# A change to a kernel

A Trainium2 kernel in raw Bass. Each change is traced through the code before it is run; then its result is given, and at the end why.

## The inputs

From the reference program:

~~~python
kernel_name = 'mk_pixart_seq_d4_seqx_r8_3824c5'
~~~

The reference program's inputs, by name, type and shape:

~~~text
x: float32 [16, 256, 128]
cond_1024: float32 [16, 128]
ctx_1024: float32 [16, 1601, 128]
L0_xcond_W_mod: float32 [128, 768]
L0_xcond_b_mod: float32 [768]
L0_xcond_W_qkv: float32 [128, 384]
L0_xcond_b_qkv: float32 [384]
L0_xcond_W_proj: float32 [128, 128]
L0_xcond_b_proj: float32 [128]
L0_xcond_W_qc: float32 [128, 128]
L0_xcond_b_qc: float32 [128]
L0_xcond_W_kvc: float32 [128, 256]
L0_xcond_b_kvc: float32 [256]
L0_xcond_W_cproj: float32 [128, 128]
L0_xcond_b_cproj: float32 [128]
L0_xcond_W_mlp1: float32 [128, 512]
L0_xcond_b_mlp1: float32 [512]
L0_xcond_W_mlp2: float32 [512, 128]
L0_xcond_b_mlp2: float32 [128]
L1_xcond_ln_gamma: float32 [128]
L1_xcond_ln_beta: float32 [128]
L1_xcond_Wq: float32 [128, 128]
L1_xcond_Wk: float32 [128, 128]
L1_xcond_Wv: float32 [128, 128]
L1_xcond_router_W: float32 [384, 3]
L1_xcond_router_b: float32 [3]
L1_xcond_e_w1: float32 [3, 384, 256]
L1_xcond_e_b1: float32 [3, 256]
L1_xcond_e_w2: float32 [3, 256, 128]
L1_xcond_e_b2: float32 [3, 128]
L1_xcond_gate_w1: float32 [384, 128]
L1_xcond_gate_b1: float32 [128]
L1_xcond_gate_w2: float32 [128, 128]
L1_xcond_gate_b2: float32 [128]
L1_xcond_out_w: float32 [128, 128]
L1_xcond_out_b: float32 [128]
L2_xcond_Wq: float32 [128, 128]
L2_xcond_bq: float32 [128]
L2_xcond_Wkv: float32 [128, 256]
L2_xcond_bkv: float32 [256]
L2_xcond_Wp: float32 [128, 128]
L2_xcond_bp: float32 [128]
L2_xcond_Wss_q: float32 [128, 256]
L2_xcond_bss_q: float32 [256]
L2_xcond_Wss_kv: float32 [128, 256]
L2_xcond_bss_kv: float32 [256]
L3_xcond_adaln_w: float32 [128, 768]
L3_xcond_adaln_b: float32 [768]
L3_xcond_qkv_w: float32 [128, 384]
L3_xcond_qkv_b: float32 [384]
L3_xcond_sa_proj_w: float32 [128, 128]
L3_xcond_sa_proj_b: float32 [128]
L3_xcond_q_w: float32 [128, 128]
L3_xcond_q_b: float32 [128]
L3_xcond_kv_w: float32 [128, 256]
L3_xcond_kv_b: float32 [256]
L3_xcond_ca_proj_w: float32 [128, 128]
L3_xcond_ca_proj_b: float32 [128]
L3_xcond_fc1_w: float32 [128, 512]
L3_xcond_fc1_b: float32 [512]
L3_xcond_fc2_w: float32 [512, 128]
L3_xcond_fc2_b: float32 [128]
~~~

## The kernel

This version passes the check below. Parts that the changes do not touch are left out, as marked.

~~~python
from contextlib import ExitStack
from itertools import accumulate
import concourse.bass as bass
from concourse import mybir
F32 = mybir.dt.float32
BF16 = mybir.dt.bfloat16
I32 = mybir.dt.int32
ALU = mybir.AluOpType
ACT = mybir.ActivationFunctionType
AX = mybir.AxisListType
P = 128
B = 16
NQ = 256
QT = NQ // P
S = 1601
D = 128
H = 16
HD = D // H
PAIRS = H // 2
QUADS = H // 4
ROWS = 64
MAX_ROW = 62
K_PART = (0, 0, 0, 1, 1, 2)
Q_PART = (0, 1, 2, 0, 1, 0)
LAG = 2
RING_S = 3
RING_P0 = 8
MLP = 512
MC = MLP // P
GELU_SCALE, GELU_CUBE = 0.7978845608028654, 0.044715
def after(b, per, k):
    return b * per + k + 1
def wait(eng, sem, value):
    if isinstance(value, int) and value < 1:
        return
    eng.wait_ge(sem, value)
def wait_apart(eng, sem, value, met):
    if isinstance(value, int):
        wait(eng, sem, value)
        return
    value = eng.snap(eng.to_reg(value))
    eng.wait_ge(*met)
    eng.wait_ge(sem, value)
class Semaphores:
    def __init__(self, nc):
        self.nc, self.taken = nc, []
    def __enter__(self):
        return self
    def __call__(self, name):
        self.taken.append(self.nc.alloc_semaphore(name))
        return self.taken[-1]
    def __exit__(self, *_):
        self.nc.clear_and_free_semaphores(self.taken)
        self.nc.all_engine_barrier()
def column(t, c):
    return t[:, c:c + 1]
def has_before(b):
    return not (isinstance(b, int) and b == 0)
class Attention:
    def __init__(self, name, keys, x_src, x_dst, wq, wk, wv, wo, bq, bk, bv, bo, eps, ctx=None, ctx_ln=None,
                 q_cols=None, k_cols=None, gate=None, mlp=None, after=None):
        self.name, self.keys, self.x_src, self.x_dst = name, keys, x_src, x_dst
        self.wq, self.wk, self.wv, self.wo = wq, wk, wv, wo
        self.bq, self.bk, self.bv, self.bo = bq, bk, bv, bo
        self.eps = eps
        self.ctx = ctx
        self.ctx_ln = ctx_ln
        self.q_cols = q_cols
        self.k_cols = k_cols
        self.gate = gate
        self.mlp = mlp
        self.after = after
class Weights:
    pass
def chunks_of(n, most):
    k = -(-n // most)
    out, at = [], 0
    for i in range(k):
        w = (n - at) // (k - i) + (1 if (n - at) % (k - i) else 0)
        out.append((at, w))
        at += w
    return out
class Chain:
    def __init__(self, eng, sem, base):
        self.eng, self.sem, self.base, self.n = eng, sem, base, 0
    def __call__(self, ins):
        ins.then_inc(self.sem, 1)
        self.n += 1
    def join(self):
        self.eng.wait_ge(self.sem, self.base + self.n)
    def join_apart(self, met):
        wait_apart(self.eng, self.sem, self.base + self.n, met)
RSQRT_STEPS = 3
RSQRT_LINKS = 3 + 4 * RSQRT_STEPS
def rsqrt(eng, link, spread, var, y, t, eps):
    link(eng.tensor_scalar(var, spread, eps, None, ALU.add))
    link.join()
# ... lines 98 to 101 left out
    for _ in range(RSQRT_STEPS):
# ... lines 103 to 110 left out
RING_A = 2
RING_D = 3
RING_P = 6
K_ROWS = 48
SET_ROWS = 64
M_LEAD = 0.6
def spread(items, lo, hi, weight=None):
    weight = weight or [1.0] * len(items)
    total, at, out = sum(weight), 0.0, []
    for it, w in zip(items, weight):
        out.append((lo + (hi - lo) * (at + 0.5 * w) / total, it))
        at += w
    return out
def max_units(keys):
    if keys <= 256:
        return [[(qt, 0, keys, qt * keys) for qt in range(QT)]]
    out = [[(qt, at, 512, 0)] for qt in range(QT) for at in range(0, keys - keys % 512, 512)]
    tail = keys % 512
    out.append([(qt, keys - tail, tail, qt * tail) for qt in range(QT)])
    return out
class Stream:
    def __init__(self, key, keys, items, lead):
        self.key, self.keys, self.items, self.lead = key, keys, items, lead
        self.kt = -(-keys // P)
        self.last = keys - (self.kt - 1) * P
        self.has_ctx = items[0][0].ctx is not None
        self.units = max_units(keys)
        self.nseg = sum(1 for segs in self.units for s in segs if s[0] == 0)
        self.groups = [(0, min(8, self.kt))] + ([(8, self.kt - 8)] if self.kt > 8 else [])
        def before(count):
            return [0] + list(accumulate(count(spec) for spec, _ in items))
        self.cols_to = before(lambda spec: 1 if spec.q_cols or spec.k_cols else 0)
        self.norm_to = before(lambda spec: 1 if spec.ctx_ln else 0)
        self.mlp_to = before(lambda spec: 1 if spec.mlp else 0)
        self.res_to = before(lambda spec: 1 + (1 if spec.gate is not None else 0) + (2 if spec.mlp else 0))
        self.lin_to = before(lambda spec: 2 if spec.gate is not None else 1)
def body_plan(streams, late_x):
# ... lines 148 to 158 left out
    for m, (s, units, _, _) in enumerate(macros):
        main += [[(s, 0, t)] for t in units]
        costs += [1.0] * len(units)
        prev, _, vals, ends = macros[m - 1]
# ... lines 163 to 182 left out
        for pos, (_, off, m) in placed:
# ... lines 184 to 189 left out
    for s in streams:
        def at(pos, off, *tok):
            marks.append((pos, (s, off, tok)))
        at(0.000, 1, "kq")
        at(0.720, 0, "ldr")
        if s.has_ctx:
# ... lines 196 to 204 left out
                at(0.200, 2, "q")
            at(0.701, 3, "lda")
            at(0.705, 3, "ldc")
            for i in range(4):
                at(0.100 + 0.04 * i, 2, "cs", i)
            at(0.260, 2, "ca")
            at(0.360, 2, "ctx", 0)
            at(0.420, 2, "ctx", 1)
            at(0.470, 2, "k", 0)
            at(0.520, 2, "k", 1)
            at(0.090, 1, "v", 0)
            at(0.140, 1, "v", 1)
            at(0.050, -1, "o", 0)
# ... lines 218 to 242 left out
def stage_list(streams, late_x):
    plan = body_plan(streams, late_x)
    first = min(-3 - s.lead for s in streams)
    last = max(len(s.items) - s.lead for s in streams)
    out = []
    for b in range(first, last + 1):
        for s, off, tok in plan:
            i = b + off + s.lead
            if 0 <= i < len(s.items):
                spec = s.items[i][0]
                if tok[0] in ("cs", "ca") and not spec.ctx_ln:
                    continue
                if tok[0] == "lda" and not (spec.q_cols or spec.k_cols):
                    continue
                if tok[0] in ("ln2", "x2t", "h", "tanh", "gm", "fc2") and not spec.mlp:
                    continue
                out.append((tok, s, i))
    return out
ACT_RING = ("S", "T", "xt", "q", "ctx", "k", "v", "Rt", "ot", "proj", "x2t", "h", "fc2")
PE_WORK = {"S": 0.23, "T": 0.23, "V": 0.52, "M": 0.23, "xt": 0.37, "q": 0.6, "ctx": (1.02, 0.63), "k": (1.9, 1.22), "v": (1.98, 1.31), "Rt": 0.25,
           "o": 0.6, "ot": 0.37, "proj": 0.64, "x2t": 0.43, "h": 1.92, "fc2": 1.98}
ACT_WORK = {"S": 1.03, "T": 1.03, "oev": 0.39, "xt": 0.39, "q": 0.94, "ctx": (1.02, 0.65), "k": (1.05, 0.7), "v": (1.03, 0.86), "Rt": 0.37,
            "ot": 0.48, "proj": 0.38, "x2t": 0.59, "h": 1.9, "fc2": 0.38, "tanh": 1.05}
DVE_WORK = {"M": 1.26, "Rn": 1.15, "ln": 1.0, "ln2": 1.0, "cs": 0.9, "ca": 2.2, "gm": 1.21, "o": 0.65}
SELF_WORK = 0.5
LATENCY, SLACK = 0.2, 0.25
MAX_LATE, MAX_EARLY = 2, 12
class Clocks:
    def __init__(self):
        self.pe = self.act = self.dve = 0.0
        self.a_free, self.d_free = [0.0] * RING_A, [0.0] * RING_D
    def work(self, table, s, tok):
        w = table.get(tok[0], 0.0)
        if tok[0] in ("ctx", "k", "v"):
            return (w[tok[1]] if s.has_ctx else SELF_WORK) if w else 0.0
        return w
    def banks_free(self):
        return max(self.d_free[-RING_D], self.d_free[1 - RING_D])
# ... lines 281 to 304 left out
    def put(item):
        clocks.take(item[0], item[1])
        out.append(item)
# ... lines 308 to 310 left out
        tok, s, i = item
# ... lines 312 to 317 left out
        if tok[0] in ("S", "T", "V", "k", "v", "h", "fc2", "ctx", "q") and not late and clocks.banks_free() <= clocks.pe + SLACK:
# ... lines 319 to 326 left out
def attention_phase(nc, nm, streams, cols_d, rows_d, ident_d, late_x, fill_late):
    PROG = merge_maxima(stage_list(streams, late_x))
    na, nd, ns, nv, no, out_before, values_before = {}, {}, {}, {}, {}, {}, {}
    for tok, s, i in PROG:
        if tok[0] in ACT_RING:
# ... lines 332 to 337 left out
        if tok[0] in ("S", "T"):
# ... lines 339 to 349 left out
        for spec, _ in s.items:
            if spec not in specs:
                specs.append(spec)
    def last_value(unit):
        tok, key, i = unit
        return nv[("V", tok[1], 2 * tok[2] + 1 if tok[0] == "S" else last_keys[key]), key, i]
    def a_done(tok, s, i):
        return na[tok, s.key, i] + 1
    def last_score(s, i):
        return a_done(("T", QUADS - 1) if s.last < P else ("S", QUADS - 1, s.kt // 2 - 1, 1), s, i)
    with Semaphores(nc) as sems, ExitStack() as ctx:
        def sb(name, shape, dt=F32):
            return ctx.enter_context(nc.sbuf_tensor(f"{nm}_{name}", shape, dt))
        def sem(name):
            return sems(f"{nm}_{name}")
        aunit = [ctx.enter_context(nc.psum_tensor(f"{nm}_aunit{i}", [P, 1024], F32)) for i in range(RING_A)]
        dbank = [ctx.enter_context(nc.psum_tensor(f"{nm}_dbank{i}", [P, 512], F32)) for i in range(RING_D)]
        obank = ctx.enter_context(nc.psum_tensor(f"{nm}_obank", [P, 512], F32))
        NC = cols_d.shape[2]
# ... lines 369 to 372 left out
        for j, spec in enumerate(specs):
# ... lines 374 to 384 left out
        for s in streams:
# ... lines 386 to 406 left out
            if s.norm_to[-1]:
                s.cstats, s.cagg = sb(f"{m}_cstats", [P, s.kt, 6]), sb(f"{m}_cagg", [P, s.kt, 2])
                s.cs_v, s.cs_y, s.cs_m = (sb(f"{m}_{n}", [P, s.kt]) for n in ("cs_v", "cs_y", "cs_m"))
            if s.mlp_to[-1]:
# ... lines 411 to 415 left out
                s.x2a, s.x2 = sb(f"{m}_x2a", [P, QT, D]), sb(f"{m}_x2", [P, QT, D])
            s.filled, s.zeroed = sem(f"{m}_filled"), sem(f"{m}_zeroed")
            s.fills = 6 if s.last == P else 10
            s.x_in, s.a_cols, s.c_in = sem(f"{m}_x_in"), sem(f"{m}_a_cols"), sem(f"{m}_c_in")
            s.ln_st, s.ln_p, s.x_ln = sem(f"{m}_ln_stats"), sem(f"{m}_ln_small"), sem(f"{m}_x_ln")
            s.c_st, s.c_p, s.c_ln = sem(f"{m}_ctx_stats"), sem(f"{m}_ctx_small"), sem(f"{m}_c_ln")
            s.q_r, s.q_mid, s.q_sp = sem(f"{m}_q_rest"), sem(f"{m}_q_mid"), sem(f"{m}_q_split")
            s.k_hi, s.k_r, s.k_mid, s.k_sp = sem(f"{m}_k_high"), sem(f"{m}_k_rest"), sem(f"{m}_k_mid"), sem(f"{m}_k_split")
            s.q_st, s.k_st = sem(f"{m}_q_stacked"), sem(f"{m}_k_stacked")
            s.m_neg, s.m_bf, s.m_hl = sem(f"{m}_max_neg"), sem(f"{m}_max_bf"), sem(f"{m}_max_hi_lo")
            s.m_st = [sem(f"{m}_max_stacked0"), sem(f"{m}_max_stacked1")]
            s.d_den = sem(f"{m}_denominators")
            s.x_res, s.d_lin, s.d_x1 = sem(f"{m}_x_res"), sem(f"{m}_d_lin"), sem(f"{m}_d_x1")
# ... lines 429 to 437 left out
        N_CONSTS = 1 + sum(8 + (4 if spec.mlp else 0) for spec in specs)
        @block.sync
        def _(sp):
            def const(dst, src, slow=False):
                sp.dma_start(dst, src, allow_slow_non_contiguous=slow).then_inc(consts, 16)
            def col(v):
                return v.rearrange("(c p) -> p c", p=P)
            def rows(v):
                return v.rearrange("(o n) -> o n", o=1).to_broadcast([P, D])
# ... lines 447 to 460 left out
            for tok, s, i in PROG:
                k, (spec, n), w = tok[0], s.items[i], i % 2
                if k == "ldx":
# ... lines 464 to 466 left out
                    wait(sp, s.x_ln, i * QT)
                    sp.dma_start(s.xin[:], spec.x_src[n].rearrange("(t p) d -> p t d", p=P)).then_inc(s.x_in, 16)
                elif k == "lda":
                    if i:
# ... lines 471 to 474 left out
                elif k == "ldc":
                    if i:
                        sp.wait_ge(a_full, a_done(("ctx", len(s.groups) - 1), s, i - 1))
                    src, kt = spec.ctx[n], s.kt
                    sp.dma_start(s.cin[:, 0:kt - 1, :], src[0:(kt - 1) * P, :].rearrange("(t p) d -> p t d", p=P)).then_inc(s.c_in, 16)
                    sp.dma_start(s.cin[0:s.last, kt - 1, :], src[(kt - 1) * P:s.keys, :]).then_inc(s.c_in, 16)
                elif k == "kq":
                    sp.wait_ge(s.filled, s.fills)
                    if i >= 2:
                        sp.wait_ge(a_full, last_score(s, i - 2))
                    sp.wait_ge(s.q_sp, i + 1)
                    for t in range(6):
                        for par in range(2):
# ... lines 488 to 500 left out
                elif k == "ldr":
                    wait(sp, s.d_x1, i)
                    wait(sp, s.d_x2, s.mlp_to[i])
                    sp.dma_start(s.xres[:], spec.x_src[n].rearrange("(t p) d -> p t d", p=P)).then_inc(s.x_res, 16)
                    if spec.gate is not None:
                        sp.dma_start(s.gate[:], rows_d[n][spec.gate:spec.gate + 1, :].to_broadcast([P, D])).then_inc(s.x_res, 16)
                    if spec.mlp:
                        sp.dma_start(s.dcols[:], cols_d[n]).then_inc(s.x_res, 16)
                        sp.dma_start(s.dgate[:], rows_d[n][spec.mlp["gate"]:spec.mlp["gate"] + 1, :].to_broadcast([P, D])).then_inc(s.x_res, 16)
                elif k == "st":
                    dst = spec.x_dst[n].rearrange("(t p) d -> p t d", p=P)
                    if spec.mlp:
                        sp.wait_ge(s.d_x2, s.mlp_to[i] + 1)
                        sp.dma_start(dst, s.x2[:]).then_inc(s.x_out, 16)
                    else:
                        sp.wait_ge(s.d_x1, i + 1)
                        sp.dma_start(dst, s.x1[:]).then_inc(s.x_out, 16)
            for s in streams:
                sp.wait_ge(s.x_out, 16 * len(s.items))
        @block.vector
        def _(dve):
            def fill(s):
                dve.memset(s.kst[0][:], 1.0).then_inc(s.filled, 1)
                full = s.kt - 1 if s.last < P else s.kt
                for i in range(2):
                    dve.memset(s.vaug[i][:, 0:full], 1.0).then_inc(s.filled, 1)
                    if s.last < P:
                        dve.memset(s.vaug[i][0:SET_ROWS, full], 1.0).then_inc(s.filled, 1)
                        dve.memset(s.vaug[i][SET_ROWS:P, full], 0.0).then_inc(s.zeroed, 1)
                if s.last < P:
                    dve.wait_ge(s.zeroed, 2)
                    for i in range(2):
                        dve.memset(s.vaug[i][SET_ROWS:s.last, full], 1.0).then_inc(s.filled, 1)
            dve.memset(obank[:], 0.0).then_inc(ones_set, 1)
            for s in streams:
                if s.norm_to[-1]:
                    dve.memset(s.cagg[:], 0.0)
                if s.key not in fill_late:
                    fill(s)
            dve.memset(one[:], 1.0)
            dve.wait_ge(consts, 16 * N_CONSTS)
            for spec in specs:
                w = spec.w
                for dst, src in ((w.wqp, w.wq), (w.wkp, w.wk)):
                    for par in range(2):
                        dve.tensor_copy(dst[:, par * ROWS:(par + 1) * ROWS].rearrange("p (d b) -> p d b", b=PAIRS),
                                        src.rearrange("p (b par d) -> p par d b", par=2, d=HD)[:, par])
                if spec.mlp:
                    dve.tensor_scalar(w.b1_half[:], w.b1[:], 0.5, None, ALU.mult)
                for i in range(2):
                    for par in range(2):
# ... lines 552 to 560 left out
            for tok, s, i in PROG:
                k, (spec, n) = tok[0], s.items[i]
                if k == "M":
# ... lines 564 to 567 left out
                    for par in range(2):
                        N = nd[tok, s.key, i, par]
# ... lines 570 to 587 left out
                elif k == "ln":
                    dve.wait_ge(s.x_in, (i + 1) * 16)
                    wait(dve, s.x_ln, i * QT)
                    for t in range(QT):
                        dve.bn_stats(s.stats[:, t, :], s.xin[:, t, :]).then_inc(s.ln_st, 1)
                    dve.wait_ge(s.ln_st, 2 * QT * i + QT)
                    for t in range(QT):
                        dve.bn_aggr(s.agg[:, t, :], s.stats[:, t, :]).then_inc(s.ln_st, 1)
                elif k == "cs":
                    if tok[1] == 0:
                        dve.wait_ge(s.c_in, (i + 1) * 32)
                    for t in range(s.kt):
                        if t * 4 // s.kt == tok[1]:
                            rows = s.last if t == s.kt - 1 else P
                            dve.bn_stats(s.cstats[0:rows, t, :], s.cin[0:rows, t, :]).then_inc(s.c_st, 1)
                elif k == "ca":
                    j = s.norm_to[i]
                    dve.wait_ge(s.c_st, 2 * s.kt * j + s.kt)
                    wait(dve, s.c_ln, j * s.kt)
                    for t in range(s.kt):
                        rows = s.last if t == s.kt - 1 else P
                        dve.bn_aggr(s.cagg[0:rows, t, :], s.cstats[0:rows, t, :]).then_inc(s.c_st, 1)
                elif k == "o":
                    qt, N = tok[1], nd[tok, s.key, i]
                    dve.wait_ge(d_full, N + 1)
                    if i:
# ... lines 614 to 636 left out
        def _(act):
            act.wait_ge(consts, 16 * N_CONSTS)
            act.wait_ge(biases, 3)
            for tok, s, i in PROG:
                k, (spec, n) = tok[0], s.items[i]
                w = spec.w
                if k in ACT_RING:
                    N = na[tok, s.key, i]
# ... lines 645 to 660 left out
                elif k == "xt":
# ... lines 662 to 664 left out
                    if spec.q_cols:
                        act.wait_ge(s.a_cols, 16 * (s.cols_to[i] + 1))
                        act.activation(s.xmt[:], src[:, 0:NQ], ACT.Identity, bias=column(s.acols, spec.q_cols[1]),
                                       scale=column(s.acols, spec.q_cols[0])).then_inc(a_free, 1)
                    else:
                        act.activation(s.xmt[:], src[:, 0:NQ], ACT.Identity).then_inc(a_free, 1)
# ... lines 671 to 675 left out
                elif k == "ctx":
# ... lines 677 to 682 left out
                    if spec.k_cols:
                        act.wait_ge(s.a_cols, 16 * (s.cols_to[i] + 1))
                        act.activation(dst, src[:, 0:width], ACT.Identity, bias=column(s.acols, spec.k_cols[1]),
                                       scale=column(s.acols, spec.k_cols[0])).then_inc(a_free, 1)
                    else:
                        act.activation(dst, src[:, 0:width], ACT.Identity).then_inc(a_free, 1)
# ... lines 689 to 722 left out
                elif k == "x2t":
                    act.wait_ge(a_full, N + 1)
                    act.wait_ge(s.x_res, s.res_to[i + 1] * 16)
                    act.activation(s.x2t[:], src[:, 0:NQ], ACT.Identity, bias=column(s.dcols, spec.mlp["cols"][1]),
                                   scale=column(s.dcols, spec.mlp["cols"][0])).then_inc(a_free, 1)
                elif k == "h":
                    act.wait_ge(a_full, N + 1)
# ... lines 730 to 741 left out
        def _(pool):
            def fill(s):
                for i in range(2):
                    pool.memset(s.qst[i][:], 0.0).then_inc(s.filled, 1)
                pool.memset(s.kst[1][:], 1.0).then_inc(s.filled, 1)
# ... lines 747 to 750 left out
            for tok, s, i in PROG:
                k, (spec, n) = tok[0], s.items[i]
                w = spec.w
                if k == "ln":
                    pool.wait_ge(s.ln_st, 2 * QT * (i + 1))
                    pool.tensor_scalar(s.rs_v[:], s.agg[:, :, 1], spec.eps, None, ALU.add).then_inc(s.ln_p, 1)
                    pool.tensor_scalar(s.rs_m[:], s.agg[:, :, 0], -1.0, None, ALU.mult).then_inc(s.ln_p, 1)
                    pool.wait_ge(s.ln_p, 3 * i + 2)
                    pool.tensor_tensor(s.rs_y[:], s.rs_v[:], mhalf[:, 0:QT], ALU.pow).then_inc(s.ln_p, 1)
                    pool.wait_ge(s.ln_p, 3 * i + 3)
                    if i:
                        pool.wait_ge(a_full, a_done(("xt",), s, i - 1))
                    for t in range(QT):
                        pool.tensor_scalar(s.xn[:, t, :], s.xin[:, t, :], s.rs_m[:, t:t + 1], s.rs_y[:, t:t + 1], ALU.add, ALU.mult).then_inc(s.x_ln, 1)
                elif k == "ca":
                    j = s.norm_to[i]
                    pool.wait_ge(s.c_st, 2 * s.kt * (j + 1))
                    pool.tensor_scalar(s.cs_v[:], s.cagg[:, :, 1], spec.ctx_ln, None, ALU.add).then_inc(s.c_p, 1)
                    pool.tensor_scalar(s.cs_m[:], s.cagg[:, :, 0], -1.0, None, ALU.mult).then_inc(s.c_p, 1)
                    pool.wait_ge(s.c_p, 3 * j + 2)
                    pool.tensor_tensor(s.cs_y[:], s.cs_v[:], mhalf[:, 0:s.kt], ALU.pow).then_inc(s.c_p, 1)
                    pool.wait_ge(s.c_p, 3 * j + 3)
                    for t in range(s.kt):
                        rows = s.last if t == s.kt - 1 else P
# ... lines 775 to 799 left out
                elif k == "proj":
# ... lines 801 to 804 left out
                    if spec.gate is not None:
                        pool.tensor_tensor(s.x1a[:], s.x1a[:], s.gate[:].unsqueeze(1).to_broadcast([P, QT, D]), ALU.mult).then_inc(s.d_lin, 1)
                        pool.wait_ge(s.d_lin, s.lin_to[i] + 2)
                    wait(pool, s.d_x2, s.mlp_to[i])
# ... lines 809 to 811 left out
                elif k == "ln2":
                    j = s.mlp_to[i]
                    pool.wait_ge(s.ln2_st, 2 * QT * (j + 1))
                    pool.tensor_scalar(s.r2_v[:], s.ag2[:, :, 1], spec.mlp["eps"], None, ALU.add).then_inc(s.ln2_p, 1)
                    pool.tensor_scalar(s.r2_m[:], s.ag2[:, :, 0], -1.0, None, ALU.mult).then_inc(s.ln2_p, 1)
                    pool.wait_ge(s.ln2_p, 3 * j + 2)
                    pool.tensor_tensor(s.r2_y[:], s.r2_v[:], mhalf[:, 0:QT], ALU.pow).then_inc(s.ln2_p, 1)
# ... lines 819 to 846 left out
        def _(pe):
# ... lines 848 to 855 left out
            for tok, s, i in PROG:
                k, (spec, n), b2 = tok[0], s.items[i], i % 2
                w = spec.w
                if k in ACT_RING:
                    N = na[tok, s.key, i]
# ... lines 861 to 926 left out
                elif k == "ctx":
                    t0, cnt = s.groups[tok[1]]
                    if not spec.ctx_ln:
                        pe.wait_ge(s.c_in, (i + 1) * 32)
                    for t in range(t0, t0 + cnt):
                        rows = s.last if t == s.kt - 1 else P
                        if spec.ctx_ln:
                            pe.wait_ge(s.c_ln, s.norm_to[i] * s.kt + t + 1)
                        ins = pe.transpose(dst[:, (t - t0) * P:(t - t0) * P + rows], s.cin[0:rows, t, :], ident[0:rows, 0:rows])
                    ins.then_inc(a_full, 1)
# ... lines 937 to 985 left out
N_COLS = 19
N_ROWS = 5
ROUTER_ROW = 4
EXPERTS = 3
RH = 256
L0_COLS, L2_COLS, L3_COLS, L1_COLS = 0, 4, 8, 12
def modulation(nc, w, cols_d, rows_d, ident_d):
    with Semaphores(nc) as sems, ExitStack() as ctx:
        def sb(name, shape, dt=F32):
            return ctx.enter_context(nc.sbuf_tensor(f"mod_{name}", shape, dt))
        def sem(name):
            return sems(f"mod_{name}")
# ... lines 998 to 1010 left out
        cols, rows = sb("cols", [P, B, N_COLS]), sb("rows", [B, N_ROWS, D])
        tbank = ctx.enter_context(nc.psum_tensor("mod_t", [P, 512], F32))
        cbank = ctx.enter_context(nc.psum_tensor("mod_c", [P, 512], F32))
        rbank = [ctx.enter_context(nc.psum_tensor(f"mod_r{i}", [P, 512], F32)) for i in range(2)]
# ... lines 1015 to 1037 left out
        def _(sp):
            for dst, src, slow in loads:
                sp.dma_start(dst, src, allow_slow_non_contiguous=slow).then_inc(loaded, 16)
            sp.wait_ge(moved, N_COLS + 3)
            sp.dma_start(cols_d.rearrange("b p c -> p b c"), cols[:]).then_inc(out, 16)
            sp.dma_start(rows_d, rows[:]).then_inc(out, 16)
            sp.wait_ge(out, 32)
        @block.scalar
        def _(act):
            act.wait_ge(loaded, 16 * len(loads))
            act.activation(half[:], cond[:], ACT.Copy, scale=0.5).then_inc(made, 1)
            act.wait_ge(made, 1)
            act.activation(tanh_[:], half[:], ACT.Tanh).then_inc(made, 1)
        @block.vector
        def _(dve):
            dve.memset(ones[:], 1.0).then_inc(ready, 1)
            dve.memset(rows[:], 0.0).then_inc(ready, 1)
            dve.wait_ge(made, 2)
            dve.scalar_tensor_tensor(out=silu[:], in0=tanh_[:], scalar=1.0, in1=half[:], op0=ALU.add, op1=ALU.mult).then_inc(made, 1)
            dve.wait_ge(turned, 1)
            dve.tensor_copy(silu_t[:], tbank[:, 0:B])
            dve.tensor_copy(cond_t[:], tbank[:, B:2 * B]).then_inc(turned, 1)
            dve.wait_ge(products, 1)
            for c, (_, bias, _, op, by) in enumerate(columns):
                dve.tensor_scalar(cols[:, :, c], cbank[:, c * B:(c + 1) * B], bias, by, ALU.add, op).then_inc(moved, 1)
            dve.wait_ge(products, 2)
            dve.wait_ge(ready, 2)
            for i in range(2):
                dve.tensor_copy(rows[:, 2 * i:2 * i + 2, :], rbank[i][0:B, 0:2 * D].rearrange("b (c n) -> b c n", n=D)).then_inc(moved, 1)
            dve.tensor_copy(rows[:, ROUTER_ROW, 0:EXPERTS], rbank[0][0:B, 2 * D:2 * D + EXPERTS]).then_inc(moved, 1)
        @block.tensor
        def _(pe):
            pe.wait_ge(loaded, 16 * len(loads))
            pe.wait_ge(ready, 1)
            pe.wait_ge(made, 3)
            pe.transpose(tbank[:, 0:B], silu[:], ident[0:B, 0:B])
            pe.transpose(tbank[:, B:2 * B], cond[:], ident[0:B, 0:B]).then_inc(turned, 1)
            pe.wait_ge(turned, 2)
            for c, (wt, _, src, _, _) in enumerate(columns):
                ins = pe.matmul(cbank[:, c * B:(c + 1) * B], wt, src[:], start=True, stop=True)
            ins.then_inc(products, 1)
            for i, (wt, bt) in enumerate(((w0, brow0), (w3, brow3))):
                for k, c in enumerate((2, 5)):
                    dst = rbank[i][0:B, k * D:(k + 1) * D]
                    pe.matmul(dst, silu_t[:], wt[:, c], start=True, stop=False)
                    pe.matmul(dst, ones[:], bt[0:1, c], start=False, stop=True)
            dst = rbank[0][0:B, 2 * D:2 * D + EXPERTS]
            pe.matmul(dst, cond_t[:], wr[:], start=True, stop=False)
            pe.matmul(dst, ones[:], brow_r[:], start=False, stop=True).then_inc(products, 1)
def expert_stages(nb, groups):
    plan = [("xt", 2), ("p", 1, 0, 0), ("h", 0, 0), ("qk", 2), ("x", 1, 1), ("p", 1, 0, 1), ("dn", 1), ("r", 0), ("h", 0, 1),
            ("c", 2, 0), ("p", 1, 0, 2), ("p", 1, 0, 3), ("rb", 1), ("h", 0, 2), ("c", 2, 1), ("p", 1, 1, 0), ("c", 2, 2),
            ("g1", 0), ("p", 1, 1, 1), ("c", 2, 3), ("s", 2, 0), ("p", 1, 1, 2), ("p", 1, 1, 3), ("e", 0, 0), ("e", 0, 1), ("g2", 0),
            ("x", 2, 0), ("ln", 3), ("pc", 1), ("s", 2, 1), ("rt", 0), ("ev", 1), ("o", 0)]
    out = []
    for b in range(-3, nb):
        for tok in plan:
            n = b + tok[1]
            if 0 <= n < nb:
                out.append((tok[0], tok[2:], n))
    return out
def expert_layer(nc, w, x_src, x_dst, ctx_d, cols_d, rows_d, ident_d, nb):
    KEYS, KT = S, -(-S // P)
    LAST = KEYS - (KT - 1) * P
    CH = chunks_of(KEYS, 512)
    NCH = len(CH)
    TG = [(g, min(4, KT - g)) for g in range(0, KT, 4)]
    EPS = 1e-5
    SCALE = D ** -0.5
    RING_U = 4
    BIAS_ROWS = 96
    PROG = expert_stages(nb, len(TG))
    RING = ("xt", "qk", "c", "p", "rb", "pc", "ev", "r", "h", "g1", "e", "g2", "rt", "o")
# ... lines 1111 to 1114 left out
    HIDDEN = EXPERTS + 1
    ACCS = EXPERTS - 1
    R_PER = 5
    READS_NXT = [("qk", ()), ("r", ()), ("h", (EXPERTS - 1,)), ("g1", ())]
    READS_EVT = [("r", ()), ("h", (EXPERTS - 1,)), ("g1", ())]
    with Semaphores(nc) as sems, ExitStack() as ctx:
        def sb(name, shape, dt=F32):
            return ctx.enter_context(nc.sbuf_tensor(f"moe_{name}", shape, dt))
        def sem(name):
            return sems(f"moe_{name}")
        def bank(name):
            return ctx.enter_context(nc.psum_tensor(f"moe_bank_{name}", [P, 512], F32))
# ... lines 1127 to 1167 left out
        x_in, c_in, cols_in = [sem(f"x_in{i}") for i in range(5)], [sem(f"c_in{i}") for i in range(3)], [sem(f"cols_in{i}") for i in range(2)]
# ... lines 1169 to 1181 left out
        COL_LOADS = 2 * 16
        def filled(k, arg, n):
            return u_full, nu[k, arg, n] + 1
        def moved(k, arg, n):
            N = nu[k, arg, n]
            return u_free[N % RING_U], N // RING_U + 1
        def all_read(eng, reads, n):
            for k, arg in reads:
                eng.wait_ge(*filled(k, arg, n))
        def move_probs(eng, copy, arg, n):
            qt, g = arg
            t0, cnt = TG[g]
            N = nu["p", arg, n]
# ... lines 1195 to 1205 left out
        def _(sp):
            def load_x(n):
                if n < nb:
                    wait(sp, x_sum, n - 4)
                    sp.dma_start(xin[n % 5][:], x_src[n].rearrange("(t p) d -> p t d", p=P)).then_inc(x_in[n % 5], 16)
            def load_c(n):
                if n < nb:
                    if n >= 3:
                        sp.wait_ge(*filled("pc", (), n - 3))
                    src = ctx_d[n]
                    sp.dma_start(cin[n % 3][:, 0:KT - 1, :], src[0:(KT - 1) * P, :].rearrange("(t p) d -> p t d", p=P)).then_inc(c_in[n % 3], 16)
                    sp.dma_start(cin[n % 3][0:LAST, KT - 1, :], src[(KT - 1) * P:KEYS, :]).then_inc(c_in[n % 3], 16)
            def load_cols(n):
                if n < nb:
                    wait(sp, x_sum, n - 1)
                    sp.dma_start(acols[n % 2][:], cols_d[n]).then_inc(cols_in[n % 2], 16)
                    sp.dma_start(rrow[n % 2][:], rows_d[n][ROUTER_ROW:ROUTER_ROW + 1, 0:EXPERTS].to_broadcast([P, EXPERTS])).then_inc(cols_in[n % 2], 16)
            def store(n):
                sp.wait_ge(x_sum, n + 1)
                sp.dma_start(x_dst[n].rearrange("(t p) d -> p t d", p=P), xo[:]).then_inc(x_out, 16)
            load_x(0)
            for dst, src, slow in consts_list[0:6]:
                sp.dma_start(dst, src, allow_slow_non_contiguous=slow).then_inc(consts, 16)
            load_c(0)
            for dst, src, slow in consts_list[6:]:
                sp.dma_start(dst, src, allow_slow_non_contiguous=slow).then_inc(consts, 16)
            load_x(1)
            load_c(1)
            for part in range(3):
                row = 32 * part
                sp.dma_start(braw[row:row + 1, 0:EXPERTS, :], w["e_b2"].rearrange("(o e) n -> o e n", o=1)).then_inc(b_in, 16)
                sp.dma_start(braw[row:row + 1, EXPERTS, :], w["gate_b2"].rearrange("(o n) -> o n", o=1)).then_inc(b_in, 16)
                sp.dma_start(braw[row:row + 1, EXPERTS + 1, :], w["out_b"].rearrange("(o n) -> o n", o=1)).then_inc(b_in, 16)
            load_x(2)
            load_c(2)
            load_x(3)
            load_cols(0)
            load_cols(1)
            for n in range(nb):
                load_c(n + 3)
                store(n)
                load_x(n + 4)
                load_cols(n + 2)
            sp.wait_ge(x_out, 16 * nb)
        @block.vector
        def _(dve):
# ... lines 1252 to 1276 left out
            for k, arg, n in PROG:
                if k in RING:
                    N = nu[k, arg, n]
# ... lines 1280 to 1296 left out
                elif k == "s":
# ... lines 1298 to 1305 left out
                    dve.wait_ge(s_max, base + NCH + 1)
                    dve.tensor_scalar(nm[:, qt:qt + 1], nm[:, qt:qt + 1], SCALE, None, ALU.mult).then_inc(s_neg, 1)
                elif k == "dn":
                    dve.wait_ge(s_exp, (n + 1) * QT * NCH)
# ... lines 1310 to 1315 left out
                    for qt in range(QT):
                        dve.tensor_scalar(diag[qt][:], ident[:], rec[:, qt:qt + 1], None, ALU.mult).then_inc(s_diag, 1)
                elif k == "p" and arg[1] % 2:
                    move_probs(dve, dve.tensor_copy, arg, n)
# ... lines 1320 to 1388 left out
        def _(act):
            act.wait_ge(consts, 16 * len(consts_list))
            def copy(dst, src):
                return act.activation(dst, src, ACT.Copy)
            for k, arg, n in PROG:
                if k in RING:
                    N = nu[k, arg, n]
# ... lines 1396 to 1461 left out
        def _(pool):
            pool.memset(mhalf[:], -0.5).then_inc(ready, 1)
            pool.wait_ge(ready, 3)
            for k, arg, n in PROG:
                if k == "ln":
                    pool.wait_ge(ln_st, 2 * QT * (n + 1))
                    pool.tensor_scalar(rs_v[:], ag[:, :, 1], EPS, None, ALU.add).then_inc(ln_p, 1)
                    pool.tensor_scalar(rs_m[:], ag[:, :, 0], -1.0, None, ALU.mult).then_inc(ln_p, 1)
                    pool.wait_ge(ln_p, 3 * n + 2)
                    pool.tensor_tensor(rs_y[:], rs_v[:], mhalf[:], ALU.pow).then_inc(ln_p, 1)
                    pool.wait_ge(ln_p, 3 * n + 3)
                    if n:
                        pool.wait_ge(*filled("xt", (), n - 1))
                    for t in range(QT):
                        pool.tensor_scalar(xn[:, t, :], xin[n % 5][:, t, :], rs_m[:, t:t + 1], rs_y[:, t:t + 1], ALU.add, ALU.mult).then_inc(x_ln, 1)
                elif k == "g2":
                    pool.wait_ge(*moved("g2", (), n))
                    wait(pool, x_sum, n)
                    if n:
                        pool.wait_ge(*moved("o", (), n - 1))
                    pool.tensor_scalar(g2[:], g2t[:], 0.5, 0.5, ALU.mult, ALU.add).then_inc(g_out, 1)
                elif k == "o":
                    pool.wait_ge(*moved("o", (), n))
                    wait(pool, x_out, 16 * n)
                    pool.tensor_tensor(xo[:], y[:], xin[n % 5][:], ALU.add).then_inc(x_sum, 1)
        @block.tensor
        def _(pe):
# ... lines 1489 to 1495 left out
            for k, arg, n in PROG:
                if k in RING:
                    N = nu[k, arg, n]
# ... lines 1499 to 1519 left out
                elif k == "c":
                    t0, cnt = TG[arg[0]]
                    pe.wait_ge(c_in[n % 3], (n // 3 + 1) * 32)
                    for t in range(t0, t0 + cnt):
                        rows = LAST if t == KT - 1 else P
# ... lines 1525 to 1584 left out
def layers(nc, a, out):
    def scratch(name, shape):
        return nc.dram_tensor(name, shape, F32, kind="Internal").ap()
    cols, rows = scratch("cond_cols", (B, P, N_COLS)), scratch("cond_rows", (B, N_ROWS, D))
    xs = [scratch(f"x_after_{i}", (B, NQ, D)) for i in range(5)]
    ident = a["ident"]
    w1 = {k: a[f"L1_xcond_{k}"] for k in ("gate_w1", "gate_b1", "gate_w2", "gate_b2", "e_w1", "e_b1", "e_w2", "e_b2", "out_w", "out_b", "router_b")}
    w1["router_w"] = a["L1_xcond_router_W"]
    modulation(nc, {**w1, "cond": a["cond_1024"], "w0": a["L0_xcond_W_mod"], "b0": a["L0_xcond_b_mod"],
                    "w3": a["L3_xcond_adaln_w"], "b3": a["L3_xcond_adaln_b"], "w2q": a["L2_xcond_Wss_q"], "b2q": a["L2_xcond_bss_q"],
                    "w2k": a["L2_xcond_Wss_kv"], "b2k": a["L2_xcond_bss_kv"]}, cols, rows, ident)
    def part(w, i):
        return w[:, i * D:(i + 1) * D] if len(w.shape) == 2 else w[i * D:(i + 1) * D]
    def own(prefix, name, x_src, x_dst, qkv, qkv_b, wo, bo, first_col, gate, after=None):
        w, b = a[prefix + qkv], a[prefix + qkv_b]
        return Attention(name, NQ, x_src, x_dst, part(w, 0), part(w, 1), part(w, 2), a[prefix + wo],
                         part(b, 0), part(b, 1), part(b, 2), a[prefix + bo], 1e-6,
                         q_cols=(first_col, first_col + 1), gate=gate, after=after)
    def cross(prefix, name, x_src, x_dst, q, q_b, kv, kv_b, wo, bo, eps, ctx_ln, q_cols, k_cols, mlp, after=None):
        w, b = a[prefix + kv], a[prefix + kv_b]
        return Attention(name, S, x_src, x_dst, a[prefix + q], part(w, 0), part(w, 1), a[prefix + wo],
                         a[prefix + q_b], part(b, 0), part(b, 1), a[prefix + bo], eps, ctx=a["ctx_1024"],
                         ctx_ln=ctx_ln, q_cols=q_cols, k_cols=k_cols, mlp=mlp, after=after)
    def batches(spec):
        return [(spec, n) for n in range(B)]
    p0, p2, p3 = "L0_xcond_", "L2_xcond_", "L3_xcond_"
    l0_self = own(p0, "l0_self", a["x"], xs[0], "W_qkv", "b_qkv", "W_proj", "b_proj", L0_COLS, 0)
    l0_cross = cross(p0, "l0_cross", xs[0], xs[1], "W_qc", "b_qc", "W_kvc", "b_kvc", "W_cproj", "b_cproj", 1e-6, 1e-6, None, None,
                     dict(w1=a[p0 + "W_mlp1"], b1=a[p0 + "b_mlp1"], w2=a[p0 + "W_mlp2"], b2=a[p0 + "b_mlp2"],
                          cols=(L0_COLS + 2, L0_COLS + 3), gate=1, eps=1e-6), after=("z", 0))
    attention_phase(nc, "pa", [Stream("c", S, batches(l0_cross), 0), Stream("z", NQ, batches(l0_self), 3)], cols, rows, ident, True, {"c": ("ln", "z", 1)})
    expert_layer(nc, {**w1, "wq": a["L1_xcond_Wq"], "wk": a["L1_xcond_Wk"], "wv": a["L1_xcond_Wv"],
                      "gamma": a["L1_xcond_ln_gamma"], "beta": a["L1_xcond_ln_beta"]}, xs[1], xs[2], a["ctx_1024"], cols, rows, ident, B)
    l2_cross = cross(p2, "l2_cross", xs[2], xs[3], "Wq", "bq", "Wkv", "bkv", "Wp", "bp", 1e-5, 1e-5,
                     (L2_COLS, L2_COLS + 1), (L2_COLS + 2, L2_COLS + 3), None)
    l3_self = own(p3, "l3_self", xs[3], xs[4], "qkv_w", "qkv_b", "sa_proj_w", "sa_proj_b", L3_COLS, 2, after=("c", 0))
    l3_cross = cross(p3, "l3_cross", xs[4], out, "q_w", "q_b", "kv_w", "kv_b", "ca_proj_w", "ca_proj_b", 1e-6, None, None, None,
                     dict(w1=a[p3 + "fc1_w"], b1=a[p3 + "fc1_b"], w2=a[p3 + "fc2_w"], b2=a[p3 + "fc2_b"],
                          cols=(L3_COLS + 2, L3_COLS + 3), gate=3, eps=1e-6), after=("z", 0))
    attention_phase(nc, "pb", [Stream("c", S, batches(l2_cross) + batches(l3_cross), 0), Stream("z", NQ, batches(l3_self), -4)], cols, rows, ident, False, {})
def kernel(**inputs):
    import numpy as _np
# ... lines 1627 to 1631 left out
    for name, value in {**inputs, "ident": _np.eye(128, dtype=_np.float32)}.items():
        array = _np.ascontiguousarray(value)
        arrays[f"in_{name}"] = array
        args[name] = nc.dram_tensor(f"in_{name}", array.shape, _mybir.dt.from_np(array.dtype), kind="ExternalInput").ap()
    out = nc.dram_tensor("out_x", (16, 256, 128), _mybir.dt.float32, kind="ExternalOutput").ap()
# ... lines 1637 to 1639 left out
~~~

## The check

Each version is built for the chip and then run in the instruction-level simulator with its race detector on. The run must end, and the outputs must be finite and agree with the reference within bounds. A version can fail by a data race, a semaphore race, a deadlock, NaN or inf, wrong values, a read of memory that it has not written, or a refusal by the build. The simulator fills memory that was never written with NaN and refuses most reads of bytes that still belong to an earlier tile.

## Change 1, to the kernel above

~~~diff
--- before.py
+++ after.py
@@ -58,7 +58,7 @@
     return not (isinstance(b, int) and b == 0)
 class Attention:
     def __init__(self, name, keys, x_src, x_dst, wq, wk, wv, wo, bq, bk, bv, bo, eps, ctx=None, ctx_ln=None,
-                 q_cols=None, k_cols=None, gate=None, mlp=None, after=None):
+                 q_cols=None, k_cols=None, gate=None, mlp=None, after=None, stats_in=None, stats_out=None):
         self.name, self.keys, self.x_src, self.x_dst = name, keys, x_src, x_dst
         self.wq, self.wk, self.wv, self.wo = wq, wk, wv, wo
         self.bq, self.bk, self.bv, self.bo = bq, bk, bv, bo
@@ -70,6 +70,8 @@
         self.gate = gate
         self.mlp = mlp
         self.after = after
+        self.stats_in = stats_in
+        self.stats_out = stats_out
 class Weights:
     pass
 def chunks_of(n, most):
@@ -208,6 +210,7 @@
             for i in range(4):
                 at(0.100 + 0.04 * i, 2, "cs", i)
             at(0.260, 2, "ca")
+            at(0.300, 2, "sc")
             at(0.360, 2, "ctx", 0)
             at(0.420, 2, "ctx", 1)
             at(0.470, 2, "k", 0)
@@ -250,7 +253,9 @@
             i = b + off + s.lead
             if 0 <= i < len(s.items):
                 spec = s.items[i][0]
-                if tok[0] in ("cs", "ca") and not spec.ctx_ln:
+                if tok[0] in ("cs", "ca", "sc") and not spec.ctx_ln:
+                    continue
+                if tok[0] == "cs" and spec.stats_in is not None or tok[0] == "sc" and spec.stats_out is None:
                     continue
                 if tok[0] == "lda" and not (spec.q_cols or spec.k_cols):
                     continue
@@ -419,6 +424,7 @@
             s.x_in, s.a_cols, s.c_in = sem(f"{m}_x_in"), sem(f"{m}_a_cols"), sem(f"{m}_c_in")
             s.ln_st, s.ln_p, s.x_ln = sem(f"{m}_ln_stats"), sem(f"{m}_ln_small"), sem(f"{m}_x_ln")
             s.c_st, s.c_p, s.c_ln = sem(f"{m}_ctx_stats"), sem(f"{m}_ctx_small"), sem(f"{m}_c_ln")
+            s.stats_kept, s.stats_in = sem(f"{m}_stats_kept"), sem(f"{m}_stats_in")
             s.q_r, s.q_mid, s.q_sp = sem(f"{m}_q_rest"), sem(f"{m}_q_mid"), sem(f"{m}_q_split")
             s.k_hi, s.k_r, s.k_mid, s.k_sp = sem(f"{m}_k_high"), sem(f"{m}_k_rest"), sem(f"{m}_k_mid"), sem(f"{m}_k_split")
             s.q_st, s.k_st = sem(f"{m}_q_stacked"), sem(f"{m}_k_stacked")
@@ -478,6 +484,14 @@
                     src, kt = spec.ctx[n], s.kt
                     sp.dma_start(s.cin[:, 0:kt - 1, :], src[0:(kt - 1) * P, :].rearrange("(t p) d -> p t d", p=P)).then_inc(s.c_in, 16)
                     sp.dma_start(s.cin[0:s.last, kt - 1, :], src[(kt - 1) * P:s.keys, :]).then_inc(s.c_in, 16)
+                    if spec.stats_in is not None:
+                        j = s.norm_to[i]
+                        if j:
+                            sp.wait_ge(s.c_p, 3 * j - 1)
+                        sp.dma_start(s.cagg[:], spec.stats_in[n].rearrange("p (t e) -> p t e", e=2)).then_inc(s.stats_in, 16)
+                elif k == "sc":
+                    sp.wait_ge(s.c_st, 2 * s.kt * (s.norm_to[i] + 1))
+                    sp.dma_start(spec.stats_out[n].rearrange("p (t e) -> p t e", e=2), s.cagg[:]).then_inc(s.stats_kept, 16)
                 elif k == "kq":
                     sp.wait_ge(s.filled, s.fills)
                     if i >= 2:
@@ -517,6 +531,7 @@
                         sp.dma_start(dst, s.x1[:]).then_inc(s.x_out, 16)
             for s in streams:
                 sp.wait_ge(s.x_out, 16 * len(s.items))
+                wait(sp, s.stats_kept, 16 * sum(1 for spec, _ in s.items if spec.stats_out is not None))
         @block.vector
         def _(dve):
             def fill(s):
@@ -533,7 +548,7 @@
                         dve.memset(s.vaug[i][SET_ROWS:s.last, full], 1.0).then_inc(s.filled, 1)
             dve.memset(obank[:], 0.0).then_inc(ones_set, 1)
             for s in streams:
-                if s.norm_to[-1]:
+                if s.norm_to[-1] and s.items[0][0].stats_in is None:
                     dve.memset(s.cagg[:], 0.0)
                 if s.key not in fill_late:
                     fill(s)
@@ -600,10 +615,12 @@
                         if t * 4 // s.kt == tok[1]:
                             rows = s.last if t == s.kt - 1 else P
                             dve.bn_stats(s.cstats[0:rows, t, :], s.cin[0:rows, t, :]).then_inc(s.c_st, 1)
-                elif k == "ca":
+                elif k == "ca" and spec.stats_in is None:
                     j = s.norm_to[i]
                     dve.wait_ge(s.c_st, 2 * s.kt * j + s.kt)
                     wait(dve, s.c_ln, j * s.kt)
+                    if spec.stats_out is not None:
+                        wait(dve, s.stats_kept, 16 * j)
                     for t in range(s.kt):
                         rows = s.last if t == s.kt - 1 else P
                         dve.bn_aggr(s.cagg[0:rows, t, :], s.cstats[0:rows, t, :]).then_inc(s.c_st, 1)
@@ -764,7 +781,11 @@
                         pool.tensor_scalar(s.xn[:, t, :], s.xin[:, t, :], s.rs_m[:, t:t + 1], s.rs_y[:, t:t + 1], ALU.add, ALU.mult).then_inc(s.x_ln, 1)
                 elif k == "ca":
                     j = s.norm_to[i]
-                    pool.wait_ge(s.c_st, 2 * s.kt * (j + 1))
+                    if spec.stats_in is None:
+                        pool.wait_ge(s.c_st, 2 * s.kt * (j + 1))
+                    else:
+                        pool.wait_ge(s.stats_in, 16 * (j + 1))
+                        pool.wait_ge(s.c_in, 32 * (i + 1))
                     pool.tensor_scalar(s.cs_v[:], s.cagg[:, :, 1], spec.ctx_ln, None, ALU.add).then_inc(s.c_p, 1)
                     pool.tensor_scalar(s.cs_m[:], s.cagg[:, :, 0], -1.0, None, ALU.mult).then_inc(s.c_p, 1)
                     pool.wait_ge(s.c_p, 3 * j + 2)
@@ -1600,23 +1621,24 @@
         return Attention(name, NQ, x_src, x_dst, part(w, 0), part(w, 1), part(w, 2), a[prefix + wo],
                          part(b, 0), part(b, 1), part(b, 2), a[prefix + bo], 1e-6,
                          q_cols=(first_col, first_col + 1), gate=gate, after=after)
-    def cross(prefix, name, x_src, x_dst, q, q_b, kv, kv_b, wo, bo, eps, ctx_ln, q_cols, k_cols, mlp, after=None):
+    def cross(prefix, name, x_src, x_dst, q, q_b, kv, kv_b, wo, bo, eps, ctx_ln, q_cols, k_cols, mlp, after=None, stats_in=None, stats_out=None):
         w, b = a[prefix + kv], a[prefix + kv_b]
         return Attention(name, S, x_src, x_dst, a[prefix + q], part(w, 0), part(w, 1), a[prefix + wo],
                          a[prefix + q_b], part(b, 0), part(b, 1), a[prefix + bo], eps, ctx=a["ctx_1024"],
-                         ctx_ln=ctx_ln, q_cols=q_cols, k_cols=k_cols, mlp=mlp, after=after)
+                         ctx_ln=ctx_ln, q_cols=q_cols, k_cols=k_cols, mlp=mlp, after=after, stats_in=stats_in, stats_out=stats_out)
     def batches(spec):
         return [(spec, n) for n in range(B)]
+    stats = scratch("ctx_stats", (B, P, 26))
     p0, p2, p3 = "L0_xcond_", "L2_xcond_", "L3_xcond_"
     l0_self = own(p0, "l0_self", a["x"], xs[0], "W_qkv", "b_qkv", "W_proj", "b_proj", L0_COLS, 0)
     l0_cross = cross(p0, "l0_cross", xs[0], xs[1], "W_qc", "b_qc", "W_kvc", "b_kvc", "W_cproj", "b_cproj", 1e-6, 1e-6, None, None,
                      dict(w1=a[p0 + "W_mlp1"], b1=a[p0 + "b_mlp1"], w2=a[p0 + "W_mlp2"], b2=a[p0 + "b_mlp2"],
-                          cols=(L0_COLS + 2, L0_COLS + 3), gate=1, eps=1e-6), after=("z", 0))
+                          cols=(L0_COLS + 2, L0_COLS + 3), gate=1, eps=1e-6), after=("z", 0), stats_out=stats)
     attention_phase(nc, "pa", [Stream("c", S, batches(l0_cross), 0), Stream("z", NQ, batches(l0_self), 3)], cols, rows, ident, True, {"c": ("ln", "z", 1)})
     expert_layer(nc, {**w1, "wq": a["L1_xcond_Wq"], "wk": a["L1_xcond_Wk"], "wv": a["L1_xcond_Wv"],
                       "gamma": a["L1_xcond_ln_gamma"], "beta": a["L1_xcond_ln_beta"]}, xs[1], xs[2], a["ctx_1024"], cols, rows, ident, B)
     l2_cross = cross(p2, "l2_cross", xs[2], xs[3], "Wq", "bq", "Wkv", "bkv", "Wp", "bp", 1e-5, 1e-5,
-                     (L2_COLS, L2_COLS + 1), (L2_COLS + 2, L2_COLS + 3), None)
+                     (L2_COLS, L2_COLS + 1), (L2_COLS + 2, L2_COLS + 3), None, stats_in=stats)
     l3_self = own(p3, "l3_self", xs[3], xs[4], "qkv_w", "qkv_b", "sa_proj_w", "sa_proj_b", L3_COLS, 2, after=("c", 0))
     l3_cross = cross(p3, "l3_cross", xs[4], out, "q_w", "q_b", "kv_w", "kv_b", "ca_proj_w", "ca_proj_b", 1e-6, None, None, None,
                      dict(w1=a[p3 + "fc1_w"], b1=a[p3 + "fc1_b"], w2=a[p3 + "fc2_w"], b2=a[p3 + "fc2_b"],
~~~

### Trace

1. The diff, hunk by hunk.
- `Attention.__init__` and the following hunk: two new fields, `stats_in` and `stats_out`.
- `body_plan`: a new token `"sc"` at 0.300, offset 2, for context streams.
- `stage_list`: `sc` is filtered with `cs`/`ca`; `cs` is dropped where `stats_in` is set, `sc` where `stats_out` is None.
- Semaphores `s.stats_kept` and `s.stats_in` are added per stream.
- SP: `ldc` gains a DMA DRAM -> `s.cagg`, behind a wait on `c_p`; `sc` stores `s.cagg` to DRAM. A final wait on `stats_kept` follows.
- DVE: the memset of `cagg` is skipped when the first spec has `stats_in`; `ca` is skipped with `stats_in`, and waits `stats_kept` with `stats_out`.
- Pool `ca`: with `stats_in`, waits on `stats_in` and `c_in` replace the `c_st` wait.
- `layers`: DRAM scratch `(B, P, 26)`, written by `l0_cross` and read by `l2_cross`.

2. Shapes. For S = 1601, kt = 13 and last = 1601 - 1536 = 65. `cagg` is [128, 13, 2], 26 fp32 per partition. `spec.stats_out[n]` is [128, 26] and becomes [128, 13, 2] under "p (t e) -> p t e" with e=2. Both sides are fp32, there is no cast, and the issuer is SP between SBUF and DRAM. The innermost run is contiguous. The operands are legal. The Stream's `stats_in` is a semaphore, while `spec.stats_in` is an AP on another object; the two names never meet on one object.

3. Filter. `tok[0] == "cs" and spec.stats_in is not None or tok[0] == "sc" and spec.stats_out is None` binds as two conjunctions. Phase pa, `l0_cross`: cs, ca and sc all kept. Phase pb, `l2_cross`: cs and sc dropped, ca kept. `l3_cross` has `ctx_ln` None, so all three are dropped. The `before` counts are unaffected: `norm_to` is 0..16 in both phases, flat at 16 over the l3 items. The bodies of `merge_maxima` and `body_plan` are partly left out; `Clocks.work` uses `table.get(tok[0], 0.0)`, so an unlisted token costs nothing.

4. Store in pa, values. DVE adds 13 in `cs` and 13 in `ca` per item. SP at `sc` waits 26*(j+1): 26 at j=0, 208 at j=7, 416 at j=15. That is exactly the end of item j's `bn_aggr`. Can item j+1's increments meet it early? They come later on the same in-order DVE queue, so no. Are all the bytes that the DMA reads written? Partitions 65..127 of tile 12 come only from `dve.memset(s.cagg[:], 0.0)`, which carries no increment. It precedes the `bn_aggr` on the DVE, whose queue the Trainium skill calls strict FIFO, and a later DVE instruction behind many intervening ones raises `c_st`. The DMA therefore sees zeros there, finite ones.

5. Overwrite in pa. `bn_aggr` of item j must not land before store j-1 has read. The line is `wait(dve, s.stats_kept, 16 * j)`: skipped at j=0, 16 at j=1, 240 at j=15. Could two stores in flight share the count? Store j is issued only after c_st 26*(j+1), which comes after DVE has passed 16*j. At most one is outstanding, so 16*j means the full sixteen of each earlier store. The Pool read of the same bytes is still held off by `wait(dve, s.c_ln, j * s.kt)`.

6. Deadlock in pa? SP now blocks at `sc` for `ca` of the same item, placed 0.040 earlier in the body. DVE's `ca` j waits for store j-1, which is one body earlier. DVE must also get through its earlier `cs`, whose `ldc` stands at 0.705 offset 3, thus in the previous body. SP's own printed branches are ldx, lda, ldc, kq, ldr and st; nothing printed that DVE needs before `ca` is issued by SP after `sc`. `kq` for offset 1 stands at 0.000, before `sc`; `ldr` at 0.720 serves later tokens. All new edges point backwards in PROG, and no cycle appears. How M is moved is left out; the printed SP branches do not include M.

7. End of pa. SP waits `stats_kept` 16*16 = 256 for stream c; for z the value is 0 and `wait` returns. Pa's scratch writes have thus landed before the phase closes and `all_engine_barrier` runs. The load in pb comes two phases later and is ordered after the writes. The clear of `stats_kept` is likewise after its last increment.

8. Load in pb. At i=0, j=0: no wait, DMA into `cagg`. Its memset is gone, so who writes the tail of tile 12? The DMA covers all 128 partitions and 26 columns, zeros included. Before the Pool read there is `pool.wait_ge(s.stats_in, 16 * (j + 1))`. At j=1, SP waits `c_p` 2; at j=15, 44. Pool adds three per item: `cs_v`, `cs_m`, `cs_y`, and `cs_y` is issued only at 3j+2. So 3j-1 = 3(j-1)+2 means both `cagg` readers of the previous item have completed. For j=1 that is 2, the right pair. The off-by-one suspicion closes on these numbers. One `stats_in` DMA is in flight at a time, because the next follows a Pool step behind the previous wait.

9. SP order in pb. The `c_p` wait sits after `sp.wait_ge(a_full, a_done(("ctx", ...), s, i - 1))`. That PE step already waits on `c_ln` up to 13*j, which Pool raises after `c_p`. The new wait is therefore already met when reached and adds no cycle.

10. Removed chain in pb. Formerly Pool `ca` was behind DVE, which waited `c_ln` j*13. This also ordered Pool's rewrite of `cs_v`, `cs_m` and `cs_y` after the previous item's normalisation reads across the Q7 cores; the Trainium skill, on GPSIMD, warns that consecutive Pool instructions are no barrier between cores. Is that order lost? Now the Pool write waits `stats_in` 16*(j+1). That DMA was issued after `a_full` of the last ctx group of i-1, and PE waited `c_ln` (j-1)*13 + t + 1 through t=12, i.e. 13*j. The order survives through SP and PE.

11. `cin` in pb. DVE no longer reads it. Pool's normalisation needs the context landed: `pool.wait_ge(s.c_in, 32 * (i + 1))` covers both DMAs of item i (32, then 256 at i=7, then 512 at i=15). The next `ldc` is held by `a_full`, so no foreign increments fill the count. PE waits `c_ln`, which follows from it. The l3 items still use `c_in` on PE with the full index i, and the context load is issued for every item.

12. Values. Both layers take `ctx=a["ctx_1024"]`, and item n is the same batch in both. The stored quantities are mean and variance before eps; Pool adds `spec.ctx_ln` afterwards (1e-6, then 1e-5). DVE computes them from `cin` before Pool starts, since Pool waits for all of `c_st`. The zero tail gives (1e-5)^-0.5, finite. Does any printed line in pb still wait on `c_st`? Only the DVE and SP branches that do not run there. The setting of `mhalf` is left out; a Pool wait on DVE's `c_st` is not shown as its guard.

13. Space: no SBUF or PSUM growth, and four more semaphores per phase that are returned at its end. The total cannot be formed, but the growth is small.

14. Weighing. No fault was found. The riskiest new access is the DMA into `cagg` in pb, closed by `sp.wait_ge(s.c_p, 3 * j - 1)` and, for the Pool scalars, by the `a_full` wait in front of it. Second is the store of `cagg` in pa, closed by `stats_kept`. Remaining doubt lies in the left-out scheduling lines. The forecast is a pass.

Verdict before the run: it passes the check (chance of passing: 91 in 100).

### Result

The version passed the check. It also gave the right result on a Trainium2 chip.

## Why change 1 passed

A near version failed with a data race:

~~~text
RaceCondition: Single-core race (core 0)
WRITE(pb_c_cagg) without proper synchronization with prior op WRITE(pb_c_cagg) which is DVE instruction #3849, but this WRITE is only synchronized with DVE instructions through #3847. The current op is SDMA packets on HWDGE queue of SP (qSPDynamicHW) engines 0,1,2,3,4,5,6,7,8,9,10,11,12,13,14,15 (#1303 on engine 0).
Prior Instruction I-39488 : DVE Memset out=[dt.float32@pb_c_cagg_set:[[26, 128], [1, 26]]] mode=Const constant=0 
[cut]
~~~

From that version to this one:

~~~diff
--- before.py
+++ after.py
@@ -549,5 +549,5 @@
             dve.memset(obank[:], 0.0).then_inc(ones_set, 1)
             for s in streams:
-                if s.norm_to[-1]:
+                if s.norm_to[-1] and s.items[0][0].stats_in is None:
                     dve.memset(s.cagg[:], 0.0)
                 if s.key not in fill_late:
~~~

The easiest place to break is the first load in phase pb. At `i` = 0, `j` = 0 both `if i:` (before the `a_full` wait) and `if j:` (before `sp.wait_ge(s.c_p, 3 * j - 1)`) skip their waits. Nothing printed inside pb makes SP wait for a DVE instruction of pb before this first write of `s.cagg`. That is safe only if no DVE instruction in pb writes the buffer without an order against this load. The condition `s.items[0][0].stats_in is None` ensures it, because the first context item of pb has `stats_in`. `elif k == "ca" and spec.stats_in is None` likewise drops `bn_aggr`.

The near version kept `dve.memset(s.cagg[:], 0.0)` in pb. It has no `then_inc`, and the DMA waits on nothing from it. The message names this pair: the SP queue's write of `pb_c_cagg` against the DVE Memset, #3849, with synchronisation only through #3847. The deciding rule comes from the code and the message: two writes of the same bytes on different engines need an order between them, such as a wait.

Dropping the memset leaves no hole, since the load fills all 128 partitions and 26 columns. The tail of tile 12 carries the zeros pa stored. In pa the memset remains, but the only DMA on `s.cagg` there is a read after `c_st`, behind `bn_aggr` on the DVE's FIFO queue. Later pb loads are ordered by `c_p`.

The trace in hindsight. The forecast was right. Step 8 came nearest: "At i=0, j=0: no wait, DMA into `cagg`. Its memset is gone". It asked only who fills the tail, not whether the memset would race with the load, so the reason shown by the near run was missed.

Step 14 is false for the first load: "closed by `sp.wait_ge(s.c_p, 3 * j - 1)`". At `j` = 0 that line does not run, nor does the `a_full` wait at `i` = 0; the memset condition closes it. Step 12 is incomplete where it says "Only the DVE and SP branches": the Pool `ca` branch also prints a `c_st` wait, which does not run in pb either. The other recounted values hold: 26, 208, 416; 2 and 44; 256 and 512; four semaphores per phase.

Steps 3, 6, 11 and 12 touched left-out lines (plan merging, M's moves, the normalisation, `mhalf`). The pass settles their doubts for the simulator, and the correct result on the chip is consistent with it.

To carry over. When a DMA takes over filling a buffer that an engine used to initialise, check the first trip, where the reuse waits are skipped: the old memset must be removed or ordered before the DMA. Check also that the DMA covers every byte the memset did.
